# A change to a kernel

A Trainium2 kernel in raw Bass. Each change is traced through the code before it is run; then its result is given, and at the end why.

## The inputs

From the reference program:

~~~python
kernel_name = 'mk_adj_preln_d2_adj_r2_c40eba'
_drawn_inputs = setup_inputs
def setup_inputs(seed: int=0):
    np.random.seed(seed)
    _w = jnp.asarray
    def _rec_inputs():
        import jax
        import jax.numpy as jnp
        _gk = jax.random.key(seed)
        x = -0.0002037 + 1 * jax.random.normal(jax.random.fold_in(_gk, 1), (5000, 128), jnp.float32)
        _a = jax.random.bernoulli(jax.random.fold_in(_gk, 2), 0.0032, (5000, 5000))
        _af = _a.astype(jnp.float32)
        adj = _af
        return (x, adj)
    x, adj = _rec_inputs()
    def _L0_gnn_setup():
        import jax, jax.numpy as jnp
        import numpy as np
        N = 5000
        F = 128
        C = 16
        AL = 0.1
        EPS = 1e-12
        key = jax.random.key(seed)
        k1, k2, k3, k4 = jax.random.split(key, 4)
        A = (jax.random.uniform(k1, (N, N)) > 0.99).astype(jnp.float32)
        x = jax.random.normal(k2, (N, F), dtype=jnp.float32)
        h0 = jax.random.normal(k3, (N, F), dtype=jnp.float32)
        labels = jax.random.randint(k4, (N,), 0, C)
        y = jax.nn.one_hot(labels, C, dtype=jnp.float32)
        return {'input': x, 'A': A, 'h0': h0, 'y': y}
    _L0_gnn_all = _L0_gnn_setup()
    _L0_gnn_in = {k: v for k, v in _L0_gnn_all.items() if k in ('h0', 'y')}
    del _L0_gnn_all
    def _L1_gnn_setup():
        import jax, jax.numpy as jnp
        import numpy as np
        N = 4096
        D = 128
        ALPHA = 0.2
        NEG_INF = -9000000000000000.0
        key = jax.random.key(seed)
        k1, k2, k3, k4, k5, k6 = jax.random.split(key, 6)
        inputs = jax.random.normal(k1, (N, D), dtype=jnp.float32)
        adj = (jax.random.uniform(k2, (N, N)) < 32.0 / N).astype(jnp.float32)
        adj = jnp.maximum(adj, jnp.eye(N, dtype=jnp.float32))
        cmt_weight = jax.random.uniform(k3, (N, 1), dtype=jnp.float32)
        W = jax.random.normal(k4, (D, D), dtype=jnp.float32) * (1.0 / np.sqrt(D))
        a1 = jax.random.normal(k5, (D, 1), dtype=jnp.float32) * 0.1
        a2 = jax.random.normal(k6, (D, 1), dtype=jnp.float32) * 0.1
        return {'inputs': inputs, 'adj': adj, 'cmt_weight': cmt_weight, 'W': W, 'a1': a1, 'a2': a2}
    _L1_gnn_all = _L1_gnn_setup()
    _L1_gnn_in = {k: v for k, v in _L1_gnn_all.items() if k in ('cmt_weight', 'W', 'a1', 'a2')}
    del _L1_gnn_all
    return {'x': x, 'adj': adj, 'L0_gnn_h0': _L0_gnn_in['h0'], 'L0_gnn_y': _L0_gnn_in['y'], 'L1_gnn_cmt_weight': _L1_gnn_in['cmt_weight'], 'L1_gnn_W': _L1_gnn_in['W'], 'L1_gnn_a1': _L1_gnn_in['a1'], 'L1_gnn_a2': _L1_gnn_in['a2']}
def setup_inputs(seed=0):
    import zlib
    import numpy as np
    out = dict(_drawn_inputs(seed))
    spreads = {}
    factors = {'L1_gnn_a1': 3.676}
    for name, (base, spread) in spreads.items():
        noise = np.random.default_rng([zlib.crc32(name.encode()), seed]).standard_normal(out[name].shape)
        drawn = base * np.exp(spread * noise) if base else spread * noise
        out[name] = jnp.asarray(drawn.astype(out[name].dtype))
    for name, factor in factors.items():
        out[name] = (out[name] * factor).astype(out[name].dtype)
    return out
~~~

## The kernel

This version passes the check below. Parts that the changes do not touch are left out, as marked.

~~~python
from contextlib import ExitStack
import concourse.bass as bass
from concourse import mybir
ALU = mybir.AluOpType
ACT = mybir.ActivationFunctionType
F32 = mybir.dt.float32
F16 = mybir.dt.float16
BF16 = mybir.dt.bfloat16
U8 = mybir.dt.uint8
AX = mybir.AxisListType
RMAX = bass.bass_isa.ReduceOp.max
P = 128
N = 5000
F = 128
C = 16
GROUPS = 10
GR = N // GROUPS
T = 4
ST = (GR - P) // (T - 1)
DUP = P - ST
NT = GROUPS * T
GW = T * P
HALF = GROUPS // 2
EVAC_S = 3
SLOTS = 5
EPS = 1e-5
L1_EPS = 1e-12
H_SCALE = 1024.0
B_SCALE = 16384.0
SLOPE = 0.2
MIX = 0.9
PAIRS = NT // 2
F1 = F + 1
TW = 2 * F1 + 1
HT_STEPS, WH_STEPS = (26, 28), (30, 32)
def graph_layers(nc, x, adj, h0, y, w, a1, a2, out, spill, f1_dram):
    with ExitStack() as ctx:
        def sb(name, shape, dt=F32):
            return ctx.enter_context(nc.sbuf_tensor(name, shape, dt))
        def sem(name):
            return ctx.enter_context(nc.semaphore(name))
        mask = sb("mask", [P, HALF, NT, GW], U8)
        xs = sb("xs", [P, NT, F])
# ... lines 44 to 52 left out
        const = sb("const", [P, 8])
        rec = sb("rec", [P, T])
        den = sb("den", [P, 2, T])
        arena = sb("arena", [P, 20620])
        def at(lo, n, dt=F32):
            v = arena[:, lo:lo + n]
            return v if dt == F32 else v.bitcast(dt)
        hm = at(0, NT * TW, F16).rearrange("p (k c) -> p k c", k=NT)
        wh = at(0, NT * TW).rearrange("p (k c) -> p k c", k=NT)[:, :, F1:TW]
# ... lines 62 to 65 left out
        za = at(18944, 1024).rearrange("p (s t c) -> p s t c", s=2, t=T)
        zb = za[:, 0]
        hT = at(19968, 512)
        h0buf = hT.rearrange("p (t c) -> p t c", t=T)
        ystage = at(12920, NT * C).rearrange("p (k c) -> p k c", k=NT)
        wraw = at(13640, F)
        wT = at(13840, F)
# ... lines 73 to 78 left out
        raw_b = at(17016, T * 4 * F1).rearrange("p (t m h c) -> p t m h c", t=T, m=2, h=2)
        nf2, bcol, dcol, bwc, dwc, sc, ac, cc = (at(19576 + NT * i, NT) for i in range(8))
        mw, hsb, f1t = (at(19900 + P * i, P) for i in range(3))
        pm, gm, sm, hs1 = at(20290, 2), at(20294, 2), at(20298, 8), at(20308, 1)
        f12 = at(20480, 2 * NT)
        f1c, f2c = f12[:, 0:NT], f12[:, NT:2 * NT]
        hsum, top = at(20560, 3 * GROUPS), at(20590, 2 * GROUPS)
        sums_a = stage[:, 0:T * (F + F1)].rearrange("p (t c) -> p t c", t=T)
        sums_b = raw_b[:, :, :, 0, :]
        zs = stage[:, :].rearrange("p (t m c) -> p t m c", t=T, m=2)
        ps = ctx.enter_context(nc.psum_tensor("ps", [P, 8, 512], F32))
        bT = [ps[:, b, :].bitcast(BF16)[:, 0:GW] for b in (0, 1)]
# ... lines 91 to 93 left out
        acc_b = ps[:, :, 0:2 * F1].rearrange("p (t m) c -> p t m c", m=2)
# ... lines 95 to 97 left out
        dve_step, pool_step = sem("dve_step"), sem("pool_step")
# ... lines 99 to 101 left out
        za_set, za_split, h_set = sem("za_set"), sem("za_split"), sem("h_set")
        h0_in, h0_added = sem("h0_in"), sem("h0_added")
        adj_in = [sem(f"adj_in{i}") for i in range(SLOTS)]
        blk_t, blk_y = sem("blk_t"), sem("blk_y")
        mask_set, g_set = sem("mask_set"), sem("g_set")
        group_done, staged_a, summed_a = sem("group_done"), sem("staged_a"), sem("summed_a")
        x1_set, spilled = sem("x1_set"), sem("spilled")
# ... lines 109 to 112 left out
        hsb_set, mean_raw, mw_set = sem("hsb_set"), sem("mean_raw"), sem("mw_set")
        pm_set, gm_set, sm_set, bd_set = sem("pm_set"), sem("gm_set"), sem("sm_set"), sem("bd_set")
        row_set, ac_set, bw_set = sem("row_set"), sem("ac_set"), sem("bw_set")
        zx_set, zx_hi, xm_set = sem("zx_set"), sem("zx_hi"), sem("xm_set")
        reloaded, v_set = sem("reloaded"), sem("v_set")
        mp_set, mn_set, m_used = sem("mp_set"), sem("mn_set"), sem("m_used")
        tile_done, evac_s, evac_v = sem("tile_done"), sem("evac_s"), sem("evac_v")
        num_b, rec_b, stage_free = sem("num_b"), sem("rec_b"), sem("stage_free")
        prep, top_set = sem("prep"), sem("top_set")
        out_ready, out_done, relu_turn = sem("out_ready"), sem("out_done"), sem("relu_turn")
        dve_turn, f12_set = sem("dve_turn"), sem("f12_set")
        def rows(src, row0, width, col0=0, ncols=None):
            v = src[bass.ds(row0, GR), :] if not isinstance(row0, int) else src[row0:row0 + GR, :]
            return bass.AP(tensor=v.tensor, offset=v.offset + col0,
                           ap=[[width, P], [ST * width, T], [1, ncols or width]])
        def of_turn(q):
            return (q + HALF) % GROUPS
        def dsn(i, n):
            return slice(i, i + n) if isinstance(i, int) else bass.ds(i, n)
        def one(v, i):
            return v[:, dsn(i, 1)].rearrange("p k c -> p (k c)")
        block = ctx.enter_context(nc.Block())
        @block.sync
        def _(sp):
            def load_f1(q):
                flat = f1_dram[of_turn(q) * T:(of_turn(q) + 1) * T, :]
                sp.dma_start(f1b[:, q % HALF * GW:(q % HALF + 1) * GW],
                             bass.AP(tensor=flat.tensor, offset=flat.offset, ap=[[0, P], [1, GW]])
                             ).then_inc(f1_in, 16)
            for g in range(GROUPS):
                sp.dma_start(xs[:, g * T:(g + 1) * T, :], rows(x, g * GR, F)).then_inc(x_in[g], 16)
            for g in range(GROUPS):
                if g:
                    sp.wait_ge(h0_added, g)
                sp.dma_start(h0buf, rows(h0, g * GR, F)).then_inc(h0_in, 16)
            for s in range(HALF):
                sp.wait_ge(mask_set, (s + 1) * NT)
                sp.dma_start(spill[s], mask[:, s].rearrange("p k c -> p (k c)")).then_inc(spilled, 16)
                sp.wait_ge(spilled, (s + 1) * 16)
            sp.wait_ge(f1t_set, 1)
            sp.dma_start(f1_dram, f1t[0:NT, :]).then_inc(f1_out, 16)
            sp.wait_ge(f1_out, 16)
            load_f1(0)
            for q in range(1, HALF):
                sp.wait_ge(f1_in, q * 16)
                load_f1(q)
            for q in range(GROUPS):
                if q < HALF:
                    sp.wait_ge(v_set, (q + 1) * PAIRS)
                    sp.dma_start(mask[:, q].rearrange("p k c -> p (k c)"), spill[q]).then_inc(reloaded, 16)
                    sp.wait_ge(f1_in, (q + HALF) * 16)
                    load_f1(q + HALF)
                    sp.wait_ge(reloaded, (q + 1) * 16)
                if q == HALF - 1:
                    done = range(HALF)
                elif q >= HALF:
                    done = (q,)
                else:
                    done = ()
                for d in done:
                    sp.wait_ge(out_ready, d + 1)
                    g = (d + HALF) % GROUPS
                    o = out[g * GR:(g + 1) * GR, :]
                    sp.dma_start(bass.AP(tensor=o.tensor, offset=o.offset,
                                         ap=[[F, ST], [ST * F, T], [1, F]]),
                                 xs[0:ST, g * T:(g + 1) * T, :]).then_inc(out_done, 16)
                    sp.dma_start(out[g * GR + T * ST:(g + 1) * GR, :], xs[ST:P, g * T + T - 1, :]
                                 ).then_inc(out_done, 16)
            sp.wait_ge(out_done, 16 * 2 * GROUPS)
        @block.gpsimd
        def _(pool):
# ... lines 184 to 188 left out
            for i, done in ((ident, ident_set), (identb, identb_set)):
                nc.gpsimd.affine_select(out=i[:], in_=i[:], compare_op=ALU.not_equal, fill=1.0,
                                        base=0, pattern=[[-1, P]], channel_multiplier=1).then_inc(done, 1)
            pool.wait_ge(yt_raw, GROUPS)
            pool.wait_ge(wx_set, 2)
            def load(g, i):
                pool.dma_start(abuf[:, i % SLOTS], rows(adj, g * GR, N, i * GR, GR)
                               ).then_inc(adj_in[i % SLOTS], 16)
            def add_parts(p):
                pool.wait_ge(staged_a, p * 2 + 2)
                nc.gpsimd.tensor_tensor(sums_a[:, :, 0:F], sums_a[:, :, 0:F], sums_a[:, :, F1:F + F1],
                                        ALU.add).then_inc(summed_a, 1)
            for i in range(SLOTS):
                load(0, i)
            with pool.Fori(0, GROUPS - 1) as g:
                for i in range(GROUPS):
                    pool.wait_ge(blk_t, g * NT + (i + 1) * T)
                    load(g if i + SLOTS < GROUPS else g + 1, (i + SLOTS) % GROUPS)
                add_parts(g)
            for i in range(SLOTS):
                pool.wait_ge(blk_t, (GROUPS - 1) * NT + (i + 1) * T)
                load(GROUPS - 1, i + SLOTS)
            add_parts(GROUPS - 1)
            pool.wait_ge(pm_set, 2)
            nc.gpsimd.partition_all_reduce(gm, pm, P, RMAX).then_inc(gm_set, 1)
            pool.wait_ge(bw_set, 1)
            for c in range(GROUPS):
                if c:
                    pool.wait_ge(xm_set, c)
                for m, colv in enumerate((bwc, dwc)):
                    nc.gpsimd.tensor_tensor(
                        zs[:, :, m, :], wh[:, c * T:(c + 1) * T, 0:F1],
                        colv[:, c * T:(c + 1) * T].unsqueeze(2).to_broadcast([P, T, F1]),
                        ALU.mult).then_inc(zx_set, 1)
            pool.sem_inc(stage_free, 1)
            pool.wait_ge(ac_set, 2)
            pool.wait_ge(mw_set, 1)
            with pool.Fori(0, GROUPS) as q:
                pool.wait_ge(evac_s, q * EVAC_S + EVAC_S)
                pool.wait_ge(evac_v, q + 1)
                g4 = of_turn(q) * T
                nc.gpsimd.tensor_tensor(sums_b, sums_b, raw_b[:, :, :, 1, :], ALU.add
                                        ).then_inc(pool_step, 1)
                pool.wait_ge(pool_step, q * 7 + 3)
                for m, colv in enumerate((ac, cc)):
                    nc.gpsimd.tensor_tensor(
                        sums_b[:, :, m, :], sums_b[:, :, m, :],
                        colv[:, bass.ds(g4, T)].unsqueeze(2).to_broadcast([P, T, F1]),
                        ALU.mult).then_inc(pool_step, 1)
                pool.wait_ge(pool_step, q * 7 + 5)
                nc.gpsimd.tensor_tensor(sums_b[:, :, 0, :], sums_b[:, :, 0, :], sums_b[:, :, 1, :],
                                        ALU.add).then_inc(num_b, 1)
                pool.wait_ge(rec_b, q + 1)
                nc.gpsimd.tensor_tensor(sums_b[:, :, 1, 0:F], mw.unsqueeze(1).to_broadcast([P, T, F]),
                                        den[:, 0, :].unsqueeze(2).to_broadcast([P, T, F]), ALU.mult
                                        ).then_inc(pool_step, 1)
                pool.wait_ge(pool_step, q * 7 + 6)
                nc.gpsimd.tensor_tensor(sums_b[:, :, 0, 0:F], sums_b[:, :, 0, 0:F],
                                        sums_b[:, :, 1, 0:F], ALU.add).then_inc(pool_step, 1)
                pool.wait_ge(pool_step, q * 7 + 7)
                nc.gpsimd.tensor_tensor(sums_b[:, :, 0, 0:F], sums_b[:, :, 0, 0:F],
                                        rec[:].unsqueeze(2).to_broadcast([P, T, F]), ALU.mult
                                        ).then_inc(pool_step, 1)
                pool.wait_ge(pool_step, q * 7 + 8)
                pool.sem_inc(relu_turn, 1)
                nc.gpsimd.tensor_scalar(sums_b[:, :, 0, 0:F], sums_b[:, :, 0, 0:F], 0.0, None, ALU.max
                                        ).then_inc(pool_step, 1)
                pool.wait_ge(pool_step, q * 7 + 9)
                xg = xs[:, bass.ds(g4, T), :]
                nc.gpsimd.tensor_tensor(xg, xg, sums_b[:, :, 0, 0:F], ALU.add).then_inc(out_ready, 1)
                pool.wait_ge(out_ready, q + 1)
                pool.sem_inc(stage_free, 1)
        @block.tensor
        def _(pe):
            pe.wait_ge(ident_set, 1)
# ... lines 264 to 312 left out
            def group_a(g, first=False, final=False):
                for k in range(NT):
                    ahead = (g if k + 2 < NT else g + 1, (k + 2) % NT)
                    going = not (final and k + 2 >= NT)
                    if not first:
                        if k - 1 in HT_STEPS:
                            pe.wait_ge(ht_set, g * 2 + (HT_STEPS.index(k - 1) - 1))
                        if k - 1 in WH_STEPS:
                            pe.wait_ge(wh_out, g * 2 + (WH_STEPS.index(k - 1) - 1))
                    if going:
                        fill(*ahead)
                    if not first and k in (*HT_STEPS, *WH_STEPS):
                        pe.wait_ge(mask_set, g * NT + (k + 2))
                        if k in HT_STEPS:
                            transpose_h(g - 1, HT_STEPS.index(k))
                        else:
                            project(g - 1, WH_STEPS.index(k))
                    if k == 0 and not first:
                        pe.wait_ge(g_set, g * NT + (k + 1))
                        labels(*ahead)
                    add(g, k, first)
                    if going and (k or first):
                        labels(*ahead)
# ... lines 336 to 356 left out
            def turn(q, first=False):
                for p in range(PAIRS):
                    if first and p % 2 == 0:
                        pe.wait_ge(xm_set, p // 2 + 1)
                    pe.wait_ge(mp_set, q * PAIRS + (p + 1))
                    pe.wait_ge(mn_set, q * PAIRS + (p + 1))
                    for t in range(T):
                        if p == 0 and not first:
                            if t < EVAC_S:
                                pe.wait_ge(evac_s, q * EVAC_S + (t + 1 - EVAC_S))
                            else:
                                pe.wait_ge(evac_v, q)
                        for j in range(2):
                            k = 2 * p + j
                            for m, src in enumerate((mpos, mneg)):
                                last = nc.tensor.matmul(
                                    acc_b[:, t, m, :], src[:, p % 2, j, t * P:(t + 1) * P],
                                    xm[:, k, m].rearrange("p h c -> p (h c)"),
                                    start=(k == 0), stop=(k == NT - 1))
                        if p == PAIRS - 1:
                            last.then_inc(tile_done, 1)
                    if p < PAIRS - 1:
                        last.then_inc(m_used, 1)
                    else:
                        pe.wait_ge(tile_done, q * T + T)
                        pe.sem_inc(m_used, 1)
# ... lines 383 to 386 left out
        def _(act):
# ... lines 388 to 414 left out
            def deviation(p):
                act.wait_ge(var1_set, p + 1)
                nc.scalar.activation(inv[:, dsn(p * T, T)], mv[:, dsn(p * T, T), 1], ACT.Sqrt,
                                     bias=const[:, 0:1]).then_inc(std1_set, 1)
# ... lines 419 to 427 left out
            def group_a(g, first=False, over=False):
                for k in range(NT):
                    if k == 0 and over:
                        act.wait_ge(spilled, g * 16 - 16 * (HALF - 1))
                    act.wait_ge(blk_t, g * NT + (k + 1))
                    nc.scalar.activation(mask[:, dsn(g % HALF, 1), k, :].rearrange("p s c -> p (s c)"),
                                         bT[k % 2], ACT.Copy, scale=2.0).then_inc(mask_set, 1)
                    if first and k % T == 1 and k // T + 1 < GROUPS:
                        split_h(k // T + 1)
                    if not first:
                        if k == 1:
                            stage_a(g - 1)
                        if k == 17:
                            deviation(g - 1)
                        if k - 2 in HT_STEPS:
                            relu_h(g - 1, HT_STEPS.index(k - 2))
                        if k - 2 in WH_STEPS:
                            collect(g - 1, WH_STEPS.index(k - 2))
# ... lines 446 to 450 left out
                group_a(g, over=True)
            stage_a(GROUPS - 1)
            deviation(GROUPS - 1)
            act.wait_ge(ht_raw, 2 * GROUPS)
            for part in range(2):
                relu_h(GROUPS - 1, part)
            for part in range(2):
                collect(GROUPS - 1, part, bY[part])
            act.wait_ge(f1t_raw, 1)
            nc.scalar.copy(f1t[0:NT, :], ps[0:NT, 0, 0:P]).then_inc(f1t_set, 1)
            act.wait_ge(sm_set, 2)
            nc.scalar.activation(bcol, f2c, ACT.Exp, bias=sm[:, 0:1]).then_inc(bd_set, 1)
            nc.scalar.activation(dcol, f2c, ACT.Exp, bias=sm[:, 1:2], scale=SLOPE).then_inc(bd_set, 1)
            def hi_features(c):
                act.wait_ge(zx_set, 2 * c + 2)
                nc.scalar.copy(xm[:, c * T:(c + 1) * T, :, 0, :], zs).then_inc(zx_hi, 1)
            def positive(q, p, first):
                act.wait_ge(v_set, q * PAIRS + (p + 1))
                if p >= 2 or not first:
                    act.wait_ge(m_used, q * PAIRS + (p - 1))
                nc.scalar.activation(mpos[:, p % 2], vbuf[:, p % 4], ACT.Relu, bias=const[:, 1:2]
                                     ).then_inc(mp_set, 1)
            def evacuate(q):
                act.wait_ge(stage_free, q + 1)
                for t in range(EVAC_S):
                    act.wait_ge(tile_done, q * T + (t + 1))
                    nc.scalar.copy(raw_b[:, t].rearrange("p m h c -> p m (h c)"), acc_b[:, t]
                                   ).then_inc(evac_s, 1)
            def turn(q, first=False):
                for p in range(PAIRS):
                    positive(q, p, first)
                    if p == 0 and not first:
                        evacuate(q - 1)
                    if first and p % 2 == 0 and p // 2 + 1 < GROUPS:
                        hi_features(p // 2 + 1)
                    if first and p == 1:
                        act.wait_ge(row_set, 2)
                        nc.scalar.activation(ac, ac, ACT.Exp).then_inc(ac_set, 1)
                        nc.scalar.activation(cc, cc, ACT.Exp).then_inc(ac_set, 1)
            hi_features(0)
            turn(0, first=True)
            with act.Fori(1, GROUPS) as q:
                turn(q)
            evacuate(GROUPS - 1)
        @block.vector
        def _(dve):
            step = [0]
            def chain(ins):
                step[0] += 1
                ins.then_inc(dve_step, 1)
                dve.wait_ge(dve_step, step[0])
            chain(nc.vector.memset(hm[:, :, F:F1], 1.0))
            nc.vector.memset(hm[0:DUP].rearrange("p (g t) c -> p g t c", t=T)[:, :, 1:T, F], 0.0)
# ... lines 504 to 521 left out
            chain(nc.vector.memset(inv[0:DUP].rearrange("p (g t) -> p g t", t=T)[:, :, 1:T], 0.0))
            def normalise(dst, g, tiles=range(T)):
                for t in tiles:
                    k = g * T + t
                    last = nc.vector.tensor_scalar(dst[:, t, :], one(xs, k), mv[:, dsn(k, 1), 0],
                                                   inv[:, dsn(k, 1)], ALU.subtract, ALU.mult)
                return last
            def low_h(c):
                dve.wait_ge(za_split, 2 * c + 2)
                hg = hm[:, c * T:(c + 1) * T]
                nc.vector.tensor_tensor(hg[:, :, F1:F + F1], za[:, c % 2], hg[:, :, 0:F], ALU.subtract
                                        ).then_inc(h_set, 1)
                if c + 1 < GROUPS:
                    if c:
                        dve.wait_ge(h_set, c)
                    normalise(za[:, (c + 1) % 2], c + 1).then_inc(za_set, 1)
            def add_h0(c):
                dve.wait_ge(h0_in, 16 * (c + 1))
                dve.wait_ge(za_set, c + 1)
                xg = xs[:, c * T:(c + 1) * T, :]
                nc.vector.scalar_tensor_tensor(
                    xg.rearrange("p t c -> p (t c)"), hT, 1.0 - MIX, xg.rearrange("p t c -> p (t c)"),
                    ALU.mult, ALU.add).then_inc(h0_added, 1)
            def recip(p):
                dve.wait_ge(staged_a, p * 2 + 2)
                nc.vector.tensor_scalar(rec[:], sums_a[:, :, F], L1_EPS, H_SCALE / MIX, ALU.max, ALU.mult
                                        ).then_inc(prep, 1)
            def recip2(p):
                dve.wait_ge(prep, p * PREP + 1)
                nc.vector.reciprocal(rec[:], rec[:]).then_inc(prep, 1)
            def update(p, t):
                if t == 0:
                    dve.wait_ge(prep, p * PREP + 2)
                    dve.wait_ge(summed_a, p + 1)
                xk = one(xs, p * T + t)
                nc.vector.scalar_tensor_tensor(xk, sums_a[:, t, 0:F], rec[:, t:t + 1], xk,
                                               ALU.mult, ALU.add).then_inc(x1_set, 1)
            def moments(p, t):
                dve.wait_ge(x1_set, p * T + (t + 1))
                dve.sem_inc(dve_turn, 1)
                nc.vector.bn_stats(stats1[:, t, :], one(xs, p * T + t)).then_inc(prep, 1)
            def gather(p):
                dve.wait_ge(prep, p * PREP + 6)
# ... lines 565 to 580 left out
            NEWTON = (
# ... lines 582 to 587 left out
            PREP = 12
# ... lines 589 to 594 left out
            def sum_h(p, part):
# ... lines 596 to 599 left out
                if part:
                    last = nc.vector.tensor_reduce(hsum[:, dsn(p * 3 + 2, 1)], hv[:, 0, 0:DUP], AX.X,
                                                   ALU.add)
                last.then_inc(hs_set, 1)
            def largest(p, part):
                dve.wait_ge(wh_out, p * 2 + (part + 1))
                nc.vector.tensor_reduce(top[:, dsn(p * 2 + part, 1)], wh[:, dsn(p * T + 2 * part, 2), 0:F],
                                        AX.XY, ALU.max, apply_absolute_value=True).then_inc(top_set, 1)
            PARTS = {
                3: lambda p: recip(p), 4: lambda p: recip2(p),
                5: lambda p: update(p, 0), 6: lambda p: update(p, 1),
                7: lambda p: update(p, 2), 8: lambda p: update(p, 3),
                9: lambda p: moments(p, 0), 10: lambda p: moments(p, 1),
# ... lines 613 to 619 left out
            }
            def group_a(g, first=False):
                for k in range(NT):
                    if first and k % T == 0 and k:
                        low_h(k // T)
                    dve.wait_ge(mask_set, g * NT + (k + 1))
                    dve.wait_ge(blk_y, g * NT + (k + 1))
                    m = mask[:, dsn(g % HALF, 1), k, :].rearrange("p s c -> p (s c)")
                    nc.vector.scalar_tensor_tensor(gbuf[:, k % 4, :], m, 0.5, bY[k % 2],
                                                   ALU.mult, ALU.mult).then_inc(g_set, 1)
                    if first and k % T == 2:
                        add_h0(k // T)
                    if not first and k in PARTS:
                        PARTS[k](g - 1)
            normalise(za[:, 0], 0).then_inc(za_set, 1)
            low_h(0)
            group_a(0, first=True)
            with dve.Fori(1, GROUPS) as g:
                group_a(g)
# ... lines 639 to 641 left out
            nc.vector.tensor_copy(f12.rearrange("p (c k) -> p c k", c=2),
                                  wh[:, :, F:F + 2].rearrange("p k c -> p c k")).then_inc(f12_set, 1)
            dve.wait_ge(hs_set, 2 * GROUPS)
            dve.wait_ge(top_set, 2 * GROUPS)
# ... lines 646 to 664 left out
            nc.vector.tensor_scalar(bwc, bcol, sm[:, 3:4], B_SCALE, ALU.mult, ALU.mult)
            nc.vector.tensor_scalar(dwc, dcol, sm[:, 3:4], B_SCALE, ALU.mult, ALU.mult).then_inc(bw_set, 1)
            dve.wait_ge(mean_raw, 1)
            nc.vector.tensor_scalar(mw, ps[:, 2, 0:F], sm[:, 3:4], None, ALU.mult).then_inc(mw_set, 1)
            def low_features(c):
                dve.wait_ge(zx_hi, c + 1)
                xg = xm[:, c * T:(c + 1) * T]
                nc.vector.tensor_tensor(xg[:, :, :, 1, :], zs, xg[:, :, :, 0, :], ALU.subtract
                                        ).then_inc(xm_set, 1)
            DEN = step[0]
            def reciprocals_b(q):
                dve.wait_ge(num_b, q + 1)
                d = sums_b[:, :, 0, F]
                nc.vector.tensor_scalar(den[:, 0, :], d, 0.0, None, ALU.is_equal).then_inc(dve_step, 1)
                dve.wait_ge(dve_step, q * 3 + (DEN + 1))
                nc.vector.tensor_tensor(den[:, 1, :], d, den[:, 0, :], ALU.add).then_inc(dve_step, 1)
                dve.wait_ge(dve_step, q * 3 + (DEN + 2))
                nc.vector.reciprocal(den[:, 1, :], den[:, 1, :]).then_inc(dve_step, 1)
                dve.wait_ge(dve_step, q * 3 + (DEN + 3))
                nc.vector.tensor_scalar(rec[:], den[:, 1, :], sm[:, 2:3], None, ALU.mult).then_inc(rec_b, 1)
            def evacuate(q):
                dve.wait_ge(stage_free, q + 1)
                dve.wait_ge(tile_done, q * T + T)
                nc.vector.tensor_copy(raw_b[:, T - 1].rearrange("p m h c -> p m (h c)"), acc_b[:, T - 1]
                                      ).then_inc(evac_v, 1)
            def compare(q, p, first):
                if p >= 4 or not first:
                    dve.wait_ge(mp_set, q * PAIRS + (p - 3))
                    dve.wait_ge(mn_set, q * PAIRS + (p - 3))
                for j in range(2):
                    k = 2 * p + j
                    m = mask[:, dsn(q % HALF, 1), k, :].rearrange("p s c -> p (s c)")
                    last = nc.vector.scalar_tensor_tensor(
                        vbuf[:, p % 4, j, :], f1b[:, dsn(q % HALF * GW, GW)], nf2[:, k:k + 1], m,
                        ALU.is_gt, ALU.add)
                last.then_inc(v_set, 1)
            def negative(q, p, first):
                dve.wait_ge(v_set, q * PAIRS + (p + 1))
                if p >= 2 or not first:
                    dve.wait_ge(m_used, q * PAIRS + (p - 1))
                nc.vector.tensor_scalar(mneg[:, p % 2], vbuf[:, p % 4], 2.0, None, ALU.is_equal
                                        ).then_inc(mn_set, 1)
            def turn(q, first=False, back=False):
                for p in range(PAIRS + 1):
                    if p == 0 and back:
                        dve.wait_ge(reloaded, q * 16 - 16 * (HALF - 1))
                    if p == 0 and not first:
                        dve.wait_ge(f1_in, q * 16 + 16)
                    if first and p % 2 == 0 and p < PAIRS:
                        low_features(p // 2)
                    if first and p == 0:
                        dve.wait_ge(f1_in, 16)
                    if p < PAIRS:
                        compare(q, p, first)
                    if p == 2 and not first:
                        evacuate(q - 1)
                    if p == 6 and not first:
                        reciprocals_b(q - 1)
                    if p > 0:
                        negative(q, p - 1, first)
            turn(0, first=True)
            with dve.Fori(1, HALF) as q:
                turn(q)
            with dve.Fori(HALF, GROUPS) as q:
                turn(q, back=True)
            evacuate(GROUPS - 1)
            reciprocals_b(GROUPS - 1)
_INS = ["x", "adj", "L0_gnn_h0", "L0_gnn_y", "L1_gnn_W", "L1_gnn_a1", "L1_gnn_a2"]
def kernel(**inputs):
    import numpy as _np
# ... lines 735 to 738 left out
    for name in _INS:
        a = _np.ascontiguousarray(inputs[name])
        arrays[f"in_{name}_dram"] = a
        args.append(nc.dram_tensor(f"in_{name}_dram", a.shape, mybir.dt.from_np(a.dtype),
                                   kind="ExternalInput").ap())
    out = nc.dram_tensor("out_0_dram", (N, F), F32, kind="ExternalOutput").ap()
    spill = nc.dram_tensor("mask_spill", (HALF, P, NT * GW), U8, kind="Internal").ap()
    f1_dram = nc.dram_tensor("f1_row", (NT, P), F32, kind="Internal").ap()
# ... lines 747 to 750 left out
~~~

## The check

Each version is built for the chip and then run in the instruction-level simulator with its race detector on. The run must end, and the outputs must be finite and agree with the reference within bounds. A version can fail by a data race, a semaphore race, a deadlock, NaN or inf, wrong values, a read of memory that it has not written, or a refusal by the build. The simulator fills memory that was never written with NaN and refuses most reads of bytes that still belong to an earlier tile.

## Change 1, to the kernel above

~~~diff
--- before.py
+++ after.py
@@ -21,7 +21,6 @@
 NT = GROUPS * T
 GW = T * P
 HALF = GROUPS // 2
-EVAC_S = 3
 SLOTS = 5
 EPS = 1e-5
 L1_EPS = 1e-12
@@ -66,7 +65,7 @@
         za = at(18944, 1024).rearrange("p (s t c) -> p s t c", s=2, t=T)
         zb = za[:, 0]
         hT = at(19968, 512)
-        h0buf = hT.rearrange("p (t c) -> p t c", t=T)
+        h0buf = za[:, 1]
         ystage = at(12920, NT * C).rearrange("p (k c) -> p k c", k=NT)
         wraw = at(13640, F)
         wT = at(13840, F)
@@ -84,7 +83,7 @@
         f1c, f2c = f12[:, 0:NT], f12[:, NT:2 * NT]
         hsum, top = at(20560, 3 * GROUPS), at(20590, 2 * GROUPS)
         sums_a = stage[:, 0:T * (F + F1)].rearrange("p (t c) -> p t c", t=T)
-        sums_b = raw_b[:, :, :, 0, :]
+        num = raw_b[:, :, 0, 0, :]
         zs = stage[:, :].rearrange("p (t m c) -> p t m c", t=T, m=2)
         ps = ctx.enter_context(nc.psum_tensor("ps", [P, 8, 512], F32))
         bT = [ps[:, b, :].bitcast(BF16)[:, 0:GW] for b in (0, 1)]
@@ -116,10 +115,11 @@
         zx_set, zx_hi, xm_set = sem("zx_set"), sem("zx_hi"), sem("xm_set")
         reloaded, v_set = sem("reloaded"), sem("v_set")
         mp_set, mn_set, m_used = sem("mp_set"), sem("mn_set"), sem("m_used")
-        tile_done, evac_s, evac_v = sem("tile_done"), sem("evac_s"), sem("evac_v")
-        num_b, rec_b, stage_free = sem("num_b"), sem("rec_b"), sem("stage_free")
+        tile_done, evac, fin = sem("tile_done"), sem("evac"), sem("fin")
+        none_set, mean_in, rec_b = sem("none_set"), sem("mean_in"), sem("rec_b")
+        relu_set, stage_free = sem("relu_set"), sem("stage_free")
         prep, top_set = sem("prep"), sem("top_set")
-        out_ready, out_done, relu_turn = sem("out_ready"), sem("out_done"), sem("relu_turn")
+        out_ready, out_done = sem("out_ready"), sem("out_done")
         dve_turn, f12_set = sem("dve_turn"), sem("f12_set")
         def rows(src, row0, width, col0=0, ncols=None):
             v = src[bass.ds(row0, GR), :] if not isinstance(row0, int) else src[row0:row0 + GR, :]
@@ -144,11 +144,14 @@
             for g in range(GROUPS):
                 if g:
                     sp.wait_ge(h0_added, g)
+                else:
+                    sp.wait_ge(h_set, GROUPS)
                 sp.dma_start(h0buf, rows(h0, g * GR, F)).then_inc(h0_in, 16)
-            for s in range(HALF):
-                sp.wait_ge(mask_set, (s + 1) * NT)
-                sp.dma_start(spill[s], mask[:, s].rearrange("p k c -> p (k c)")).then_inc(spilled, 16)
-                sp.wait_ge(spilled, (s + 1) * 16)
+                if g < HALF:
+                    sp.wait_ge(mask_set, (g + 1) * NT)
+                    sp.dma_start(spill[g], mask[:, g].rearrange("p k c -> p (k c)")
+                                 ).then_inc(spilled, 16)
+                    sp.wait_ge(spilled, (g + 1) * 16)
             sp.wait_ge(f1t_set, 1)
             sp.dma_start(f1_dram, f1t[0:NT, :]).then_inc(f1_out, 16)
             sp.wait_ge(f1_out, 16)
@@ -198,9 +201,21 @@
                 pool.wait_ge(staged_a, p * 2 + 2)
                 nc.gpsimd.tensor_tensor(sums_a[:, :, 0:F], sums_a[:, :, 0:F], sums_a[:, :, F1:F + F1],
                                         ALU.add).then_inc(summed_a, 1)
+            def low_h(c):
+                pool.wait_ge(za_split, 2 * c + 2)
+                hg = hm[:, c * T:(c + 1) * T]
+                nc.gpsimd.tensor_tensor(hg[:, :, F1:F + F1], za[:, c % 2], hg[:, :, 0:F], ALU.subtract
+                                        ).then_inc(h_set, 1)
             for i in range(SLOTS):
                 load(0, i)
-            with pool.Fori(0, GROUPS - 1) as g:
+            low_h(0)
+            for i in range(GROUPS):
+                if i + 1 < GROUPS:
+                    low_h(i + 1)
+                pool.wait_ge(blk_t, (i + 1) * T)
+                load(0 if i + SLOTS < GROUPS else 1, (i + SLOTS) % GROUPS)
+            add_parts(0)
+            with pool.Fori(1, GROUPS - 1) as g:
                 for i in range(GROUPS):
                     pool.wait_ge(blk_t, g * NT + (i + 1) * T)
                     load(g if i + SLOTS < GROUPS else g + 1, (i + SLOTS) % GROUPS)
@@ -211,53 +226,6 @@
             add_parts(GROUPS - 1)
             pool.wait_ge(pm_set, 2)
             nc.gpsimd.partition_all_reduce(gm, pm, P, RMAX).then_inc(gm_set, 1)
-            pool.wait_ge(bw_set, 1)
-            for c in range(GROUPS):
-                if c:
-                    pool.wait_ge(xm_set, c)
-                for m, colv in enumerate((bwc, dwc)):
-                    nc.gpsimd.tensor_tensor(
-                        zs[:, :, m, :], wh[:, c * T:(c + 1) * T, 0:F1],
-                        colv[:, c * T:(c + 1) * T].unsqueeze(2).to_broadcast([P, T, F1]),
-                        ALU.mult).then_inc(zx_set, 1)
-            pool.sem_inc(stage_free, 1)
-            pool.wait_ge(ac_set, 2)
-            pool.wait_ge(mw_set, 1)
-            with pool.Fori(0, GROUPS) as q:
-                pool.wait_ge(evac_s, q * EVAC_S + EVAC_S)
-                pool.wait_ge(evac_v, q + 1)
-                g4 = of_turn(q) * T
-                nc.gpsimd.tensor_tensor(sums_b, sums_b, raw_b[:, :, :, 1, :], ALU.add
-                                        ).then_inc(pool_step, 1)
-                pool.wait_ge(pool_step, q * 7 + 3)
-                for m, colv in enumerate((ac, cc)):
-                    nc.gpsimd.tensor_tensor(
-                        sums_b[:, :, m, :], sums_b[:, :, m, :],
-                        colv[:, bass.ds(g4, T)].unsqueeze(2).to_broadcast([P, T, F1]),
-                        ALU.mult).then_inc(pool_step, 1)
-                pool.wait_ge(pool_step, q * 7 + 5)
-                nc.gpsimd.tensor_tensor(sums_b[:, :, 0, :], sums_b[:, :, 0, :], sums_b[:, :, 1, :],
-                                        ALU.add).then_inc(num_b, 1)
-                pool.wait_ge(rec_b, q + 1)
-                nc.gpsimd.tensor_tensor(sums_b[:, :, 1, 0:F], mw.unsqueeze(1).to_broadcast([P, T, F]),
-                                        den[:, 0, :].unsqueeze(2).to_broadcast([P, T, F]), ALU.mult
-                                        ).then_inc(pool_step, 1)
-                pool.wait_ge(pool_step, q * 7 + 6)
-                nc.gpsimd.tensor_tensor(sums_b[:, :, 0, 0:F], sums_b[:, :, 0, 0:F],
-                                        sums_b[:, :, 1, 0:F], ALU.add).then_inc(pool_step, 1)
-                pool.wait_ge(pool_step, q * 7 + 7)
-                nc.gpsimd.tensor_tensor(sums_b[:, :, 0, 0:F], sums_b[:, :, 0, 0:F],
-                                        rec[:].unsqueeze(2).to_broadcast([P, T, F]), ALU.mult
-                                        ).then_inc(pool_step, 1)
-                pool.wait_ge(pool_step, q * 7 + 8)
-                pool.sem_inc(relu_turn, 1)
-                nc.gpsimd.tensor_scalar(sums_b[:, :, 0, 0:F], sums_b[:, :, 0, 0:F], 0.0, None, ALU.max
-                                        ).then_inc(pool_step, 1)
-                pool.wait_ge(pool_step, q * 7 + 9)
-                xg = xs[:, bass.ds(g4, T), :]
-                nc.gpsimd.tensor_tensor(xg, xg, sums_b[:, :, 0, 0:F], ALU.add).then_inc(out_ready, 1)
-                pool.wait_ge(out_ready, q + 1)
-                pool.sem_inc(stage_free, 1)
         @block.tensor
         def _(pe):
             pe.wait_ge(ident_set, 1)
@@ -362,10 +330,7 @@
                     pe.wait_ge(mn_set, q * PAIRS + (p + 1))
                     for t in range(T):
                         if p == 0 and not first:
-                            if t < EVAC_S:
-                                pe.wait_ge(evac_s, q * EVAC_S + (t + 1 - EVAC_S))
-                            else:
-                                pe.wait_ge(evac_v, q)
+                            pe.wait_ge(evac, q * T + (t + 1 - T))
                         for j in range(2):
                             k = 2 * p + j
                             for m, src in enumerate((mpos, mneg)):
@@ -451,6 +416,7 @@
                 group_a(g, over=True)
             stage_a(GROUPS - 1)
             deviation(GROUPS - 1)
+            nc.scalar.activation(const[:, 2:3], const[:, 0:1], ACT.Exp)
             act.wait_ge(ht_raw, 2 * GROUPS)
             for part in range(2):
                 relu_h(GROUPS - 1, part)
@@ -462,7 +428,15 @@
             nc.scalar.activation(bcol, f2c, ACT.Exp, bias=sm[:, 0:1]).then_inc(bd_set, 1)
             nc.scalar.activation(dcol, f2c, ACT.Exp, bias=sm[:, 1:2], scale=SLOPE).then_inc(bd_set, 1)
             def hi_features(c):
-                act.wait_ge(zx_set, 2 * c + 2)
+                if c:
+                    act.wait_ge(xm_set, c)
+                for t in range(T):
+                    for m, colv in enumerate((bwc, dwc)):
+                        k = c * T + t
+                        last = nc.scalar.activation(zs[:, t, m, :], wh[:, k, 0:F1], ACT.Copy,
+                                                    scale=colv[:, k:k + 1])
+                last.then_inc(zx_set, 1)
+                act.wait_ge(zx_set, c + 1)
                 nc.scalar.copy(xm[:, c * T:(c + 1) * T, :, 0, :], zs).then_inc(zx_hi, 1)
             def positive(q, p, first):
                 act.wait_ge(v_set, q * PAIRS + (p + 1))
@@ -472,15 +446,38 @@
                                      ).then_inc(mp_set, 1)
             def evacuate(q):
                 act.wait_ge(stage_free, q + 1)
-                for t in range(EVAC_S):
+                g4 = of_turn(q) * T
+                for t in range(T):
                     act.wait_ge(tile_done, q * T + (t + 1))
-                    nc.scalar.copy(raw_b[:, t].rearrange("p m h c -> p m (h c)"), acc_b[:, t]
-                                   ).then_inc(evac_s, 1)
+                    for m, factor in enumerate((ac, cc)):
+                        last = nc.scalar.activation(raw_b[:, t, m].rearrange("p h c -> p (h c)"),
+                                                    acc_b[:, t, m, :], ACT.Copy,
+                                                    scale=factor[:, dsn(g4 + t, 1)])
+                    last.then_inc(evac, 1)
+            def edgeless(q):
+                act.wait_ge(none_set, q + 1)
+                for t in range(T):
+                    last = nc.scalar.activation(raw_b[:, t, 1, 0, 0:F], mw, ACT.Copy,
+                                                scale=den[:, 0, t:t + 1])
+                last.then_inc(mean_in, 1)
+            def divide(q):
+                act.wait_ge(rec_b, q + 1)
+                for t in range(T):
+                    last = nc.scalar.activation(raw_b[:, t, 0, 0, 0:F], raw_b[:, t, 0, 0, 0:F],
+                                                ACT.Relu, scale=rec[:, t:t + 1])
+                last.then_inc(relu_set, 1)
             def turn(q, first=False):
                 for p in range(PAIRS):
                     positive(q, p, first)
-                    if p == 0 and not first:
-                        evacuate(q - 1)
+                    if not first:
+                        if p == 0:
+                            act.wait_ge(ac_set, 2)
+                            evacuate(q - 1)
+                        if p == 6:
+                            act.wait_ge(mw_set, 1)
+                            edgeless(q - 1)
+                        if p == 9:
+                            divide(q - 1)
                     if first and p % 2 == 0 and p // 2 + 1 < GROUPS:
                         hi_features(p // 2 + 1)
                     if first and p == 1:
@@ -492,6 +489,8 @@
             with act.Fori(1, GROUPS) as q:
                 turn(q)
             evacuate(GROUPS - 1)
+            edgeless(GROUPS - 1)
+            divide(GROUPS - 1)
         @block.vector
         def _(dve):
             step = [0]
@@ -526,22 +525,10 @@
                     last = nc.vector.tensor_scalar(dst[:, t, :], one(xs, k), mv[:, dsn(k, 1), 0],
                                                    inv[:, dsn(k, 1)], ALU.subtract, ALU.mult)
                 return last
-            def low_h(c):
-                dve.wait_ge(za_split, 2 * c + 2)
-                hg = hm[:, c * T:(c + 1) * T]
-                nc.vector.tensor_tensor(hg[:, :, F1:F + F1], za[:, c % 2], hg[:, :, 0:F], ALU.subtract
-                                        ).then_inc(h_set, 1)
-                if c + 1 < GROUPS:
-                    if c:
-                        dve.wait_ge(h_set, c)
-                    normalise(za[:, (c + 1) % 2], c + 1).then_inc(za_set, 1)
-            def add_h0(c):
-                dve.wait_ge(h0_in, 16 * (c + 1))
-                dve.wait_ge(za_set, c + 1)
-                xg = xs[:, c * T:(c + 1) * T, :]
-                nc.vector.scalar_tensor_tensor(
-                    xg.rearrange("p t c -> p (t c)"), hT, 1.0 - MIX, xg.rearrange("p t c -> p (t c)"),
-                    ALU.mult, ALU.add).then_inc(h0_added, 1)
+            def rows_0(c):
+                if c >= 2:
+                    dve.wait_ge(h_set, c - 1)
+                normalise(za[:, c % 2], c).then_inc(za_set, 1)
             def recip(p):
                 dve.wait_ge(staged_a, p * 2 + 2)
                 nc.vector.tensor_scalar(rec[:], sums_a[:, :, F], L1_EPS, H_SCALE / MIX, ALU.max, ALU.mult
@@ -549,8 +536,14 @@
             def recip2(p):
                 dve.wait_ge(prep, p * PREP + 1)
                 nc.vector.reciprocal(rec[:], rec[:]).then_inc(prep, 1)
+            def add_h0(p):
+                dve.wait_ge(h0_in, p * 16 + 16)
+                xg = xs[:, dsn(p * T, T), :].rearrange("p t c -> p (t c)")
+                nc.vector.scalar_tensor_tensor(xg, h0buf.rearrange("p t c -> p (t c)"), 1.0 - MIX, xg,
+                                               ALU.mult, ALU.add).then_inc(h0_added, 1)
             def update(p, t):
                 if t == 0:
+                    dve.wait_ge(h0_added, p + 1)
                     dve.wait_ge(prep, p * PREP + 2)
                     dve.wait_ge(summed_a, p + 1)
                 xk = one(xs, p * T + t)
@@ -606,7 +599,7 @@
                 nc.vector.tensor_reduce(top[:, dsn(p * 2 + part, 1)], wh[:, dsn(p * T + 2 * part, 2), 0:F],
                                         AX.XY, ALU.max, apply_absolute_value=True).then_inc(top_set, 1)
             PARTS = {
-                3: lambda p: recip(p), 4: lambda p: recip2(p),
+                2: lambda p: add_h0(p), 3: lambda p: recip(p), 4: lambda p: recip2(p),
                 5: lambda p: update(p, 0), 6: lambda p: update(p, 1),
                 7: lambda p: update(p, 2), 8: lambda p: update(p, 3),
                 9: lambda p: moments(p, 0), 10: lambda p: moments(p, 1),
@@ -620,19 +613,17 @@
             }
             def group_a(g, first=False):
                 for k in range(NT):
-                    if first and k % T == 0 and k:
-                        low_h(k // T)
+                    if first and k % T == 0 and k // T + 2 < GROUPS:
+                        rows_0(k // T + 2)
                     dve.wait_ge(mask_set, g * NT + (k + 1))
                     dve.wait_ge(blk_y, g * NT + (k + 1))
                     m = mask[:, dsn(g % HALF, 1), k, :].rearrange("p s c -> p (s c)")
                     nc.vector.scalar_tensor_tensor(gbuf[:, k % 4, :], m, 0.5, bY[k % 2],
                                                    ALU.mult, ALU.mult).then_inc(g_set, 1)
-                    if first and k % T == 2:
-                        add_h0(k // T)
                     if not first and k in PARTS:
                         PARTS[k](g - 1)
-            normalise(za[:, 0], 0).then_inc(za_set, 1)
-            low_h(0)
+            rows_0(0)
+            rows_0(1)
             group_a(0, first=True)
             with dve.Fori(1, GROUPS) as g:
                 group_a(g)
@@ -671,22 +662,45 @@
                 xg = xm[:, c * T:(c + 1) * T]
                 nc.vector.tensor_tensor(xg[:, :, :, 1, :], zs, xg[:, :, :, 0, :], ALU.subtract
                                         ).then_inc(xm_set, 1)
-            DEN = step[0]
-            def reciprocals_b(q):
-                dve.wait_ge(num_b, q + 1)
-                d = sums_b[:, :, 0, F]
-                nc.vector.tensor_scalar(den[:, 0, :], d, 0.0, None, ALU.is_equal).then_inc(dve_step, 1)
-                dve.wait_ge(dve_step, q * 3 + (DEN + 1))
-                nc.vector.tensor_tensor(den[:, 1, :], d, den[:, 0, :], ALU.add).then_inc(dve_step, 1)
-                dve.wait_ge(dve_step, q * 3 + (DEN + 2))
-                nc.vector.reciprocal(den[:, 1, :], den[:, 1, :]).then_inc(dve_step, 1)
-                dve.wait_ge(dve_step, q * 3 + (DEN + 3))
-                nc.vector.tensor_scalar(rec[:], den[:, 1, :], sm[:, 2:3], None, ALU.mult).then_inc(rec_b, 1)
-            def evacuate(q):
-                dve.wait_ge(stage_free, q + 1)
-                dve.wait_ge(tile_done, q * T + T)
-                nc.vector.tensor_copy(raw_b[:, T - 1].rearrange("p m h c -> p m (h c)"), acc_b[:, T - 1]
-                                      ).then_inc(evac_v, 1)
+            FIN = 5
+            def add_sums(q):
+                dve.wait_ge(evac, q * T + T)
+                nc.vector.tensor_tensor(raw_b[:, :, 0], raw_b[:, :, 0], raw_b[:, :, 1], ALU.add
+                                        ).then_inc(fin, 1)
+            def add_low(q):
+                dve.wait_ge(fin, q * FIN + 1)
+                nc.vector.tensor_tensor(num, num, raw_b[:, :, 0, 1, :], ALU.add).then_inc(fin, 1)
+            def edgeless(q):
+                dve.wait_ge(fin, q * FIN + 2)
+                nc.vector.tensor_scalar(den[:, 0, :], num[:, :, F], 0.0, None, ALU.is_equal
+                                        ).then_inc(none_set, 1)
+            def whole(q):
+                dve.wait_ge(none_set, q + 1)
+                nc.vector.tensor_tensor(den[:, 1, :], num[:, :, F], den[:, 0, :], ALU.add
+                                        ).then_inc(fin, 1)
+            def invert(q):
+                dve.wait_ge(fin, q * FIN + 3)
+                nc.vector.reciprocal(den[:, 1, :], den[:, 1, :]).then_inc(fin, 1)
+            def scale_rec(q):
+                dve.wait_ge(fin, q * FIN + 4)
+                nc.vector.tensor_scalar(rec[:], den[:, 1, :], sm[:, 2:3], None, ALU.mult).then_inc(fin, 1)
+            def add_mean(q):
+                dve.wait_ge(mean_in, q + 1)
+                dve.wait_ge(fin, q * FIN + 5)
+                nc.vector.tensor_tensor(num[:, :, 0:F], num[:, :, 0:F], raw_b[:, :, 1, 0, 0:F], ALU.add
+                                        ).then_inc(rec_b, 1)
+            def result(q):
+                dve.wait_ge(relu_set, q + 1)
+                xg = xs[:, dsn(of_turn(q) * T, T), :]
+                nc.vector.tensor_tensor(xg, xg, num[:, :, 0:F], ALU.add).then_inc(out_ready, 1)
+            def free_stage(q):
+                dve.wait_ge(out_ready, q + 1)
+                dve.sem_inc(stage_free, 1)
+            RESULT = {
+                2: lambda q: add_sums(q), 3: lambda q: add_low(q), 4: lambda q: edgeless(q),
+                5: lambda q: whole(q), 6: lambda q: invert(q), 7: lambda q: scale_rec(q),
+                8: lambda q: add_mean(q), 12: lambda q: result(q), 14: lambda q: free_stage(q),
+            }
             def compare(q, p, first):
                 if p >= 4 or not first:
                     dve.wait_ge(mp_set, q * PAIRS + (p - 3))
@@ -710,25 +724,24 @@
                         dve.wait_ge(reloaded, q * 16 - 16 * (HALF - 1))
                     if p == 0 and not first:
                         dve.wait_ge(f1_in, q * 16 + 16)
-                    if first and p % 2 == 0 and p < PAIRS:
-                        low_features(p // 2)
                     if first and p == 0:
                         dve.wait_ge(f1_in, 16)
                     if p < PAIRS:
                         compare(q, p, first)
-                    if p == 2 and not first:
-                        evacuate(q - 1)
-                    if p == 6 and not first:
-                        reciprocals_b(q - 1)
+                    if first and p % 2 == 0 and p < PAIRS:
+                        low_features(p // 2)
+                    if not first and p in RESULT:
+                        RESULT[p](q - 1)
                     if p > 0:
                         negative(q, p - 1, first)
             turn(0, first=True)
+            dve.sem_inc(stage_free, 1)
             with dve.Fori(1, HALF) as q:
                 turn(q)
             with dve.Fori(HALF, GROUPS) as q:
                 turn(q, back=True)
-            evacuate(GROUPS - 1)
-            reciprocals_b(GROUPS - 1)
+            for p in sorted(RESULT):
+                RESULT[p](GROUPS - 1)
 _INS = ["x", "adj", "L0_gnn_h0", "L0_gnn_y", "L1_gnn_W", "L1_gnn_a1", "L1_gnn_a2"]
 def kernel(**inputs):
     import numpy as _np
~~~

### Trace

1. Hunks in order.
 - `EVAC_S` goes.
 - `h0buf` moves from `hT` (arena 19968..20480) to `za[:, 1]` (19456..19968).
 - `sums_b` becomes `num`.
 - `evac_s`, `evac_v`, `num_b` and `relu_turn` go; `evac`, `fin`, `none_set`, `mean_in` and `relu_set` come.
 - Sync: the first h0 load waits for `h_set` at GROUPS, and the spills join the h0 loop.
 - Pool: `low_h` arrives and group 0 is unrolled; the whole tail after `partition_all_reduce` goes, with its waits on `bw_set`, `xm_set`, `ac_set`, `mw_set`, `evac_*` and `rec_b`.
 - PE: waits on `evac`.
 - ACT: an early Exp into `const[:, 2:3]`; `hi_features` now scales `wh` by `bwc`/`dwc` into `zs`; `evacuate` scales by `ac`/`cc`; `edgeless` and `divide` are new.
 - DVE: `rows_0`, `add_h0` as part 2, the RESULT steps, `low_features` after `compare`, and one `stage_free` increment after `turn(0)`.

2. `za` hand-over in group 0. `rows_0(0)` and `rows_0(1)` run before the loop. At k=0 the test `k // T + 2 < GROUPS` gives `rows_0(2)`, which waits `h_set` 1, so `low_h(0)` has finished reading slot 0. At k=4 `rows_0(3)` waits `h_set` 2; at k=28 `rows_0(9)` waits `h_set` 8, that is `low_h(7)`, the previous user of slot 1. Is there a cycle? `low_h(i + 1)` needs `za_split` 2i+4, from ACT's `split_h(i+1)` at k=4i+1, which needs `za_set` i+2; DVE gave that at k=4(i-1) or before the loop. Pool's preceding wait is `blk_t` 4i, already behind ACT's block. Adjacency block i was requested five iterations earlier. It closes, subject to `split_h` and `add`, which are left out.

3. h0 in `za[:, 1]`. The first DMA waits `h_set` 10, so all ten `low_h` have completed; each came after its `za_split`. DMA g waits `h0_added` g, so the buffer is free. `add_h0(p)` waits `h0_in` 16(p+1), and `update(p, 0)` waits `h0_added` p+1. The normalise reads of `xs` precede through `za_set`, `za_split` and `h_set`. Who else uses arena 19456..19968 in groups 1 to 9? `zb` is the other half; `nf2` to `cc` at 19576..19896 belong to the later stage. The left-out arena lines cannot be judged.

4. Spills. Spill g is queued after h0 load g, which needs `h0_added` g, raised in group g at k=2. ACT at group 5 needs `spilled` 16 and at group 9 needs 80; spill 4 waits only `mask_set` 200, the end of group 4. There is no cycle, and each spill completes before the next.

5. Pool order in group 0. `add_parts(0)` waits `staged_a` 2, raised by ACT in group 1 at k=1. Loads for group 1, blocks 0 to 4, are already issued. The Fori from 1 continues with the same counts. That holds.

6. The removed Pool tail. Each order that its waits gave and that is still needed must reappear where the work went.
 - `ac_set` reappears in ACT's `turn` at p=0, and `mw_set` at p=6.
 - `xm_set` reappears in `hi_features` for c above 0.
 - `bw_set`: the old line was `pool.wait_ge(bw_set, 1)` before the products with `bwc` and `dwc`. Where does ACT wait for it?

7. ACT's printed stream after `f1t_set` is unbroken. It runs `act.wait_ge(sm_set, 2)`, then the Exp into `bcol`, then the Exp into `dcol` (each `.then_inc(bd_set, 1)`), then only function definitions, then `hi_features(0)`. With c=0, `if c:` skips its wait. The first instruction is `nc.scalar.activation(zs[:, t, m, :], wh[:, k, 0:F1], ACT.Copy, scale=colv[:, k:k + 1])` with k=0 and `colv = bwc`. No wait stands between the Exp into `dcol` and this read.

8. Who writes `bwc`? DVE: `nc.vector.tensor_scalar(bwc, bcol, sm[:, 3:4], B_SCALE, ...)`, then `dwc` with `.then_inc(bw_set, 1)`. It reads `bcol`, ACT's output, so it must come after that Exp. Could an unprinted ACT wait earlier in the stream cover `bw_set`? No: `bw_set` depends on `bcol` and `dcol`, which ACT has not yet produced there, so such a wait would hang. Could `sm_set` 2 order the write? No: `sm` feeds the Exp that precedes the write. The big-picture page of the Trainium skill states that engines run in parallel and synchronize only through semaphores, so nothing orders DVE's write against ACT's read.

9. Does a later line rescue it? `zx_set` is raised by ACT itself, after the reads. For c=1 the wait `xm_set` 1 comes from DVE's `low_features(0)`, later on DVE than the `bwc` write, so groups 1 to 9 are ordered. Only c=0 is exposed: four tiles by two columns, eight reads. On a natural schedule ACT goes from the `dcol` Exp straight to the copies while DVE still waits for the results. The arena bytes were last h0 data in `za[:, 1]`, so they were written before; the read would be stale rather than of unwritten memory. With the race detector on, the unordered pair is a data race.

10. RESULT chain. `fin` gets add_sums 1, add_low 2, whole 3, invert 4, scale_rec 5 per turn, which matches `FIN = 5`. `edgeless` on DVE (p=4) raises `none_set`; ACT answers at p=6; `add_mean` at p=8 waits `mean_in`; `divide` at p=9 waits `rec_b`; `result` at p=12 waits `relu_set`; `free_stage` at p=14 waits `out_ready`. ACT's p=6 and p=9 need only `v_set` that DVE issues earlier. No cycle.

11. Evacuation. PE in turn q waits `evac` 4q+t+1-4, so turn 1, tile 0 waits 1. ACT raises one per tile in order. `stage_free` is 1 after `turn(0)` and q+1 after each `free_stage`, matching `stage_free` q+1. The mean written in `raw_b[:, t, 1, 0]` follows `add_sums`, which has read it, through `fin` and `none_set`.

12. Operands. ACT reads PSUM `acc_b` with a `[P, 1]` scale, writes SBUF, and uses Copy, Relu and Exp; the Trainium skill's ScalarE page allows per-partition pointer scales. `low_h` on Pool touches SBUF only. Nothing here points to a refusal.

13. Weighing. The group 0 rearrangement and the RESULT chain count out. The certain fault is the lost `bw_set` wait: ACT's first `hi_features` reads `bwc` and `dwc` unordered with DVE's writes. It holds on every schedule and is met before any turn result exists; wrong values would only follow from it. The forecast is a data race.

Verdict before the run: it fails with a data race (chance of passing: 3 in 100).

### Result

The version failed with a data race.

~~~text
RaceCondition: Single-core race (core 0)
WRITE(arena) without proper synchronization with prior op READ(arena) which is Activation instruction #523, but this WRITE is only synchronized with Activation instructions through #518.
Prior Instruction I-3548 : ACT Activation out=[dt.float32@stage_set+129:[[1032, 128], [1, 129]]] in=[dt.float32@arena_set+129:[[20620, 128], [1, 129]], 0, dt.float32@arena_set+19736:[[20620, 128], [1, 1]], 0] func=ActivationFunctionType.Copy 
Current Instruction I-4816 : DVE TensorScalarPtr wait:S[dve_step]>=12 out=[dt.float32@arena_set+257:[[20620, 128], [259, 40]]] in=[dt.float32@arena_set+20520:[[20620, 128], [1, 40]], 0, dt.float32@arena_set+20300:[[20620, 128], [1, 1]]] op0=AluOpType.mult reverse0=False op1=AluOpType.add reverse1=False apply_transpose=False is_tensor_scalar_addr=False is_scalar_tensor_tensor=False is_tensor_tensor_scan=False negate_second_output=False 
~~~

## Trying a fix

Steps 6 to 8 found the missing `bw_set` wait. The message's I-3548 is the c=0, t=0, m=1 read: `wh` at 129, scale `dwc` at 19736. I-4816, DVE's write of `wh` column F at 257, is unordered with it and likely sits before the `bwc` write.

~~~diff
--- before.py
+++ after.py
@@ -485,4 +485,5 @@
                         nc.scalar.activation(ac, ac, ACT.Exp).then_inc(ac_set, 1)
                         nc.scalar.activation(cc, cc, ACT.Exp).then_inc(ac_set, 1)
+            act.wait_ge(bw_set, 1)
             hi_features(0)
             turn(0, first=True)
~~~

The wait restores the order that Pool's products had: `bw_set` rises after DVE's `bwc` and `dwc` writes, and likely after its write to column F of `wh`. DVE needs only `bd_set` from ACT, already issued, so no cycle forms, and later groups follow `xm_set`. The counts of `fin`, `evac` and `stage_free` hold. The risk left is a hidden fault in left-out lines, such as another user of `const[:, 2:3]` or `za[:, 1]`. Chance of passing: 84 in 100.

The patched version passed the check.

The run confirms that the one wait removes the reported race and that no second fault shows behind it; the patched version was not run on a chip. The patch cures the fault and keeps the whole change. It gives up only the start of `hi_features(0)` before `bw_set`. Two statements rest on left-out DVE lines: the place of the `wh` column F write, and "DVE needs only `bd_set` from ACT".

## Why change 1 failed

In the parent, Pool formed the products in `zs`, and `pool.wait_ge(bw_set, 1)` protected them; the later groups were held by `xm_set`, which the change kept.

The deciding rule is that of the Trainium skill's big-picture page: engines run in parallel and synchronize only through semaphores. A chip would likely read stale `bwc`, `dwc` or column F (not run).

The trace in hindsight. The forecast was right. Steps 6 to 8 decided it, and they hold. The message reports `wh` column F, while the trace named `bwc` and `dwc`. The same missing wait exposes both.

Step 10 is false in "need only `v_set`": at p=6 `positive` also waits `m_used` q·20+5, `turn` waits `mw_set`, and `edgeless` waits `none_set`; at p=9 `positive` waits `m_used` q·20+8, and `divide` waits `rec_b`.

The patched version, with one line added, settles in the simulator the doubts about `za`, the spills, the RESULT chain and the stage hand-over. Step 2 rested partly on left-out `split_h` and `add`, step 3 on left-out arena lines.

To carry over. When a block moves from one engine to another, list every wait of the removed block. For each order that is still needed, find a wait on the new engine before the first read or write that it guards, or another chain that gives the same order. Include the first trip that an `if c:` skips.
